# A change to a kernel

A Trainium2 kernel in raw Bass. Each change is traced through the code before it is run; then its result is given, and at the end why.

## The inputs

From the reference program:

~~~python
kernel_name = 'mk_audio_tower_d1_tok_audfeat512_r4_b3d935'
~~~

The reference program's inputs, by name, type and shape:

~~~text
x: float32 [64, 125, 64]
L0_tok_W: float32 [128, 320]
L0_tok_b: float32 [128]
L0_tok_gamma: float32 [128]
L0_tok_beta: float32 [128]
L0_attn_Wq: float32 [128, 128]
L0_attn_bq: float32 [128]
L0_attn_Wk: float32 [128, 128]
L0_attn_bk: float32 [128]
L0_attn_Wv: float32 [128, 128]
L0_attn_bv: float32 [128]
L0_attn_Wo: float32 [128, 128]
L0_attn_bo: float32 [128]
L0_ffn_Wr: float32 [128, 4]
L0_ffn_br: float32 [4]
L0_ffn_Wgate: float32 [4, 128, 4]
L0_ffn_bgate: float32 [4, 4]
L0_ffn_W1: float32 [16, 128, 512]
L0_ffn_W3: float32 [16, 128, 512]
L0_ffn_W2: float32 [16, 512, 128]
~~~

## The kernel

This version passes the check below. Parts that the changes do not touch are left out, as marked.

~~~python
from contextlib import ExitStack
import concourse.bass as bass
import numpy as np
from concourse import mybir
ALU = mybir.AluOpType
ACT = mybir.ActivationFunctionType
AX = mybir.AxisListType
F32 = mybir.dt.float32
F32R = mybir.dt.float32r
BF16 = mybir.dt.bfloat16
I32 = mybir.dt.int32
U32 = mybir.dt.uint32
BATCH, TIME, D_IN = 64, 125, 64
CONTEXT = 5
SEQ = TIME - (CONTEXT - 1)
N_TOK = BATCH * SEQ
D = 128
HEADS, DH = 8, 16
EPS = 1e-5
GROUPS, PER_GROUP = 4, 4
EXPERTS = GROUPS * PER_GROUP
PICKED = 4
HID = 512
HC = HID // 128
TOP_P = 0.9
P = 128
CHUNK_B = 4
CHUNKS = BATCH // CHUNK_B
CHUNK = CHUNK_B * SEQ
ROW_W = D
ROW_ID = D + EXPERTS
ROW = D + EXPERTS + 4
TILE = 512
SUB = TILE // P
CAP = N_TOK + TILE
TILES = (N_TOK * PICKED) // TILE + EXPERTS
LOGITS = GROUPS + EXPERTS
ROWS = 4
assert TILES % ROWS == 0
# ... lines 40 to 50 stand in the diff
def ds(at, n):
    return bass.ds(at, n)
def audio_tower(nc, x_t, conv_w, col_params, row_params, rope_tab, attn_w, route_w, expert_w, out):
    routed = nc.dram_tensor("routed", (EXPERTS * CAP + TILE, ROW), F32, kind="Internal").ap()
    with ExitStack() as ctx:
        def sb(name, shape, dt=F32):
            return ctx.enter_context(nc.sbuf_tensor(name, shape, dt))
        def sem(name):
            return ctx.enter_context(nc.semaphore(name))
# ... lines 60 to 77 left out
        xn_all = sb("xn_all", [P, BATCH * D])
        logits = sb("logits", [SEQ, BATCH, LOGITS])
# ... lines 80 to 89 left out
        xn = sb("xn", [SEQ, 2, D])
        xn2 = sb("xn2", [SEQ, 2, D])
        cm3 = sb("cm3", [P, 2, 3, SEQ])
        q_a = sb("q_a", [P, SEQ])
        q_b = sb("q_b", [P, SEQ])
# ... lines 95 to 101 stand in the diff
        rz = sb("rz", [SEQ, HEADS])
        att = sb("att", [SEQ, 2, HEADS, DH])
        less = sb("less", [SEQ, 160])
        pmax = sb("pmax", [SEQ, R * PROBS])
        first_p = sb("first_p", [SEQ, R * PROBS])
        second_p = sb("second_p", [SEQ, R * PROBS])
        part = sb("part", [SEQ, R * PROBS])
        ratio = sb("ratio", [SEQ, 2, R * PROBS])
        pairs = sb("pairs", [SEQ, R * PROBS, 4, 4])
        tie = sb("tie", [SEQ, 4, 4])
        rank = sb("rank", [SEQ, R * PROBS * 4])
        picks = sb("picks", [SEQ, 2, R, LOGITS])
# ... lines 114 to 123 stand in the diff
        place2 = flat[:, 128:384].rearrange("p (k b e) -> p k b e", k=2, e=EXPERTS)
        by_group = flat[:, 384:448].rearrange("p (k b g) -> p k b g", k=2, g=GROUPS)
        by_pick = flat[:, 448:576].rearrange("p (a k b g) -> p a k b g", a=2, k=2, g=GROUPS)
        slots_f = sb("slots_f", [SEQ, PICKED * R])
        slots = sb("slots", [SEQ, PICKED * R], U32)
        stage = sb("stage", [SEQ, R, ROW])
        tok_id = sb("tok_id", [SEQ, R])
# ... lines 131 to 145 left out
        def in_place_of(name, old, copies, n=TILE):
            at = taken.get(name, 0)
# ... lines 148 to 161 left out
        scores_ps = bank("scores_ps", (P, 2, 512))
        pt_ps = bank("pt_ps", (P, 2, 512))
        proj_ps = bank("proj_ps")
        dve_ps = bank("dve_ps")
# ... lines 166 to 173 stand in the diff
        v_ps = proj_ps[0:SEQ, 3 * SEQ:3 * SEQ + D]
        h_tok_ps, wo_ps, logit_ps = dve_ps[0:SEQ, 0:D], dve_ps[0:SEQ, D:2 * D], dve_ps[0:SEQ, 2 * D:2 * D + LOGITS]
        o_cm_ps = o_ps[:, 0:2 * SEQ].rearrange("p (s i) -> p s i", s=2)
        o_tok_ps = o_ps[0:SEQ, 0:2 * D].rearrange("p (h e) -> p h e", e=32)
        w_in = sem("w_in")
        x_in = [sem(f"x_in{i}") for i in range(4)]
        consts = sem("consts")
# ... lines 181 to 183 left out
        scores_done, scores_read, exp_done = sem("scores_done"), sem("scores_read"), sem("exp_done")
        otr_done, att_ready = sem("otr_done"), sem("att_ready")
        tr3_done, tr3_read = sem("tr3_done"), sem("tr3_read")
        pt_done, pt_read = sem("pt_done"), sem("pt_read")
        proj_done, proj_read = sem("proj_done"), sem("proj_read")
        pv_done, o_read = sem("pv_done"), sem("o_read")
        small_done, small_read = sem("small_done"), sem("small_read")
        mv_ready, ln_link, rstd_ready = sem("mv_ready"), sem("ln_link"), sem("rstd_ready")
        xn_ready, xn2_ready, row_ready = sem("xn_ready"), sem("xn2_ready"), sem("row_ready")
        stats1_done, h1_done, stats2_done, logits_done = sem("stats1_done"), sem("h1_done"), sem("stats2_done"), sem("logits_done")
        rz_done, shift1_done, shift2_done = sem("rz_done"), sem("shift1_done"), sem("shift2_done")
# ... lines 195 to 202 stand in the diff
        rows_in = [sem(f"rows_in{i}") for i in range(ROWS)]
        weights_in = [sem(f"weights_in{i}") for i in range(2)]
        x_done, x_read, gate_done, up_done, silu_done, hid_ready = (
            sem(n) for n in ("x_done", "x_read", "gate_done", "up_done", "silu_done", "hid_ready"))
        x_hi_done, w_hi_done, w_lo_done, hid_done, hid_hi_done = (
            sem(n) for n in ("x_hi_done", "w_hi_done", "w_lo_done", "hid_done", "hid_hi_done"))
# ... lines 209 to 215 stand in the diff
        def need(eng, s, b):
            if isinstance(b, int):
                if b < 0:
                    return
                b = min(b, BATCH - 1)
            eng.wait_ge(s, b + 1)
        def need_step(eng, s, n, first, last):
            if isinstance(n, int):
                if n < first:
# ... lines 225 to 242 stand in the diff
            with eng.Fori(1, TILES // ROWS - 1) as i:
                for u in range(ROWS):
# ... lines 245 to 298 left out
        def _(pool):
# ... lines 300 to 311 left out
            for half in range(2):
# ... lines 313 to 315 left out
                pool.wait_ge(consts, 7 + 2 * half)
                pool.affine_select(out=m, in_=m, compare_op=ALU.is_ge, fill=0.0, base=DH - 1,
                                   pattern=[[DH, 4]], channel_multiplier=-1).then_inc(consts, 1)
                pool.wait_ge(consts, 8 + 2 * half)
# ... lines 320 to 326 stand in the diff
            pool.iota(tok_id[:], pattern=[[SEQ, R]], base=0, channel_multiplier=1,
                      allow_small_or_imprecise_dtypes=True).then_inc(pool_link, 1)
            pool.iota(tile_no[:], pattern=[[1, TILES]], base=0, channel_multiplier=0,
                      allow_small_or_imprecise_dtypes=True).then_inc(pool_link, 1)
            pool.iota(expert_no[:], pattern=[[1, EXPERTS]], base=0, channel_multiplier=0,
                      allow_small_or_imprecise_dtypes=True).then_inc(pool_link, 1)
# ... lines 333 to 337 left out
            pool.iota(pad_rows[:, :, ROW_ID], pattern=[[1, SUB]], base=N_TOK, channel_multiplier=SUB,
                      allow_small_or_imprecise_dtypes=True).then_inc(pool_link, 1)
            pool.wait_ge(pool_link, 13)
            pool.affine_select(out=tie[:], in_=tie[:], compare_op=ALU.is_ge, fill=1e-37, base=0,
                               pattern=[[1, 4], [-1, 4]], channel_multiplier=0).then_inc(pool_link, 1)
            pool.wait_ge(pool_link, 14)
# ... lines 344 to 350 stand in the diff
            pool.wait_ge(tables, 1)
            pool.memset(marker[:], 0.0).then_inc(marked, 1)
            pool.dma_start(routed[EXPERTS * CAP:EXPERTS * CAP + TILE, :].rearrange("(p s) c -> p s c", s=SUB),
                           pad_rows[:]).then_inc(scattered, 16)
            pool.wait_ge(bn_var, 1)
# ... lines 356 to 362 stand in the diff
                    need_step(pool, mv_ready, n, LN_FIRST, LN_LAST)
                    pool.tensor_tensor(var_eps[:, u % 2, a:z], mv[:, u % 2, a:z, 1], eps_t[0:SEQ, a:z], ALU.add).then_inc(ln_link, 1)
                    need_step(pool, ln_link, n, LN_FIRST, LN_LAST)
                    pool.tensor_tensor(rstd[:, u % 2, a:z], var_eps[:, u % 2, a:z], minus_half[0:SEQ, a:z],
                                       ALU.pow).then_inc(rstd_ready, 1)
                if ok(n - 5):
                    need(pool, xn2_ready, n - 5)
                    pool.tensor_copy(xn_all[0:SEQ, ds((n - 5) * D, D)],
                                     xn2[:, (u - 5) % 2, :]).then_inc(row_ready, 1)
# ... lines 372 to 385 stand in the diff
                pool.wait_ge(y_rows_ready, t + 1)
                if since(t, 1):
                    pool.wait_ge(added, t * (16 * SUB))
                mark(ROUTES + t)
# ... lines 390 to 409 left out
        def _(pe):
            pe.wait_ge(w_in, 16 * 7)
            for c in range(CHUNKS):
# ... lines 413 to 418 left out
                for i, rows in ((0, P), (2, P), (4, 64)):
                    src = conv_in[0:rows, c * CHUNK_B * TIME:(c + 1) * CHUNK_B * TIME].rearrange("p (b t) -> p b t", t=TIME)
                    mm = pe.matmul(conv_ps[c % 2][:, 0:CHUNK], conv_sb[0:rows, i // 2, :], src[:, :, i:i + SEQ],
                                   start=(i == 0), stop=(i == 4))
# ... lines 423 to 444 stand in the diff
                    x = cm3[:, (u - 1) % 2, 0, :]
                    pe.matmul(qT_ps, wq_sb, x, start=True, stop=True)
                    pe.matmul(qrT_ps, wqr_sb, x, start=True, stop=True)
                    pe.matmul(vT_ps, wv_sb, x, start=True, stop=True)
                    pe.matmul(v_ps, x, wv_sb, start=True, stop=True).then_inc(proj_done, 1)
                if ok(n - 2):
# ... lines 451 to 458 stand in the diff
                    need(pe, exp_done, n - 1)
                    need(pe, pt_read, n - 2)
                    for h in range(HEADS):
                        mm = pe.transpose(pt_ps[0:SEQ, h // 4, (h % 4) * SEQ:(h % 4 + 1) * SEQ],
                                          probs[:, (u - 1) % 2, h, :], ident[0:SEQ, 0:SEQ])
                    mm.then_inc(pt_done, 1)
                if ok(n - 2):
                    need(pe, o_read, n - 2)
# ... lines 467 to 479 stand in the diff
                todo = [ok(n + 4), ok(n - 4), ok(n - 6)]
                if any(todo):
                    need_step(pe, tr3_read, n - 1, TR3_FIRST, TR3_LAST)
# ... lines 483 to 488 stand in the diff
                    if todo[1]:
                        mm = pe.matmul(wo_ps, cm3[:, (u - 1) % 2, 1, :], wo_sb, start=True, stop=True)
# ... lines 491 to 497 stand in the diff
                pe.matmul(ps, w_h, x_l, start=False, stop=False)
                return pe.matmul(ps, w_l, x_h, start=False, stop=stop)
# ... lines 500 to 502 left out
            def x_transpose(t, u):
# ... lines 504 to 506 left out
                for s in range(SUB):
                    mm = pe.transpose(x_ps[:, s * P:(s + 1) * P], x_rows[:, u % ROWS, s, 0:D], ident[:])
# ... lines 509 to 547 left out
        def _(act):
            act.wait_ge(w_in, 16 * 7)
            for c in range(CHUNKS):
                act.wait_ge(conv_done, c + 1)
# ... lines 552 to 558 stand in the diff
                                         bias=bn[:, 5:6], scale=bn[:, 4:5]).then_inc(h_ready, 1)
                if ok(n - 2):
                    need(act, pv_done, n - 2)
                    need(act, otr_done, n - 4)
                    nc.scalar.activation(o_sb[:, u % 2, :, :], o_cm_ps, ACT.Copy).then_inc(o_read, 1)
                if ok(n - 1):
                    need(act, pt_done, n - 1)
                    need(act, pv_done, n - 3)
                    for half in range(2):
                        cp = nc.scalar.activation(probs_t[:, (u - 1) % 2, 4 * half:4 * half + 4, :],
                                                  pt_ps[0:SEQ, half, 0:4 * SEQ].rearrange("p (h s) -> p h s", s=SEQ),
# ... lines 570 to 577 stand in the diff
                    need(act, proj_done, n + 1)
                    need_step(act, small_done, n - 1, SMALL_FIRST, SMALL_LAST)
                    runs = [ks] if ks[-1] - ks[0] + 1 == len(ks) else [[k] for k in ks]
                    for r in runs:
                        a, z = r[0], r[-1] + 1
                        cp = nc.scalar.activation(cm3[:, u % 2, a:z, :],
# ... lines 584 to 597 stand in the diff
                    act.wait_ge(weights_in[u % 2], loads(t, u, 2))
# ... lines 599 to 601 left out
                nc.scalar.activation(w_hi[:, u % 2, r], w_raw[:, u % 2, r], ACT.Copy).then_inc(w_hi_done, 1)
# ... lines 603 to 636 left out
        def _(dve):
# ... lines 638 to 644 left out
            nc.vector.tensor_tensor(bn[:, 4:5], bn[:, 3:4], gamma_c, ALU.mult).then_inc(bn_link, 1)
            dve.wait_ge(bn_link, 1)
# ... lines 647 to 653 stand in the diff
                if has1 or has2 or has3:
# ... lines 655 to 657 left out
                if has2:
                    h1 = resid[:, ds(n - 5, 1), :].rearrange("p b d -> p (b d)")
                    nc.vector.scalar_tensor_tensor(out=h1, in0=wo_ps, scalar=shift1[:, ds(n - 5, 1)], in1=h1,
                                                   op0=ALU.add, op1=ALU.add).then_inc(h1_done, 1)
                    need(dve, h1_done, n - 5)
# ... lines 663 to 668 stand in the diff
                if has1:
                    need(dve, stats1_done, n + 3)
                need(dve, stats2_done, n - 5)
                if ok(n - 3):
                    nc.vector.reciprocal(rz[:], o_tok_ps[:, :, DH]).then_inc(rz_done, 1)
# ... lines 674 to 679 left out
                if ok(n - 3):
                    need(dve, rz_done, n - 3)
                    need_step(dve, tr3_done, n - 2, TR3_FIRST, TR3_LAST)
                    nc.vector.tensor_tensor(att[:, (u - 3) % 2, :, :], o_tok_ps[:, :, 0:DH],
                                            rz[:].unsqueeze(2).broadcast_to([SEQ, HEADS, DH]),
# ... lines 685 to 698 stand in the diff
                    sh = shift1[:, ds(n + 3, 1)]
                    nc.vector.scalar_tensor_tensor(out=sh, in0=mv[:, p, 0, 0:1], scalar=-1.0, in1=rstd[:, p, 0:1],
                                                   op0=ALU.mult, op1=ALU.mult)
                    nc.vector.tensor_scalar(rstd1[:, p:p + 1], rstd[:, p, 0:1], 1.0, None, ALU.add).then_inc(shift1_done, 1)
# ... lines 703 to 718 left out
                if ok(n + 2):
# ... lines 720 to 723 left out
                    nc.vector.scalar_tensor_tensor(out=q_b[:], in0=qrT_ps, scalar=bqr_c, in1=rope_sb[:, 1, :],
                                                   op0=ALU.add, op1=ALU.mult).then_inc(rope_link, 1)
                    nc.vector.scalar_tensor_tensor(out=v_heads[:, p, :, :],
                                                   in0=vT_ps.unsqueeze(1).broadcast_to([P, 4, SEQ]), scalar=bv_c,
                                                   in1=head_mask[:].unsqueeze(2).broadcast_to([P, 4, SEQ]),
                                                   op0=ALU.add, op1=ALU.mult)
                    nc.vector.tensor_tensor(v_tok[:, (u + 2) % 4, :, 0:DH], v_ps.rearrange("p (h e) -> p h e", e=DH),
# ... lines 731 to 819 stand in the diff
                count[0] += 1
                ins.then_inc(table_link, 1)
                dve.wait_ge(table_link, count[0])
            dve.wait_ge(stage_ready, ROUTES)
            nc.vector.tensor_copy(ends_i[:], next_row[:]).then_inc(ends_ready, 1)
# ... lines 825 to 891 left out
def lay_out(inputs):
# ... lines 893 to 895 left out
    angle = np.arange(SEQ, dtype=np.float32)[None, :] * np.tile(theta, 2 * HEADS)[:, None]
    sign = np.tile(np.repeat(np.array([-1.0, 1.0], np.float32), DH // 2), HEADS)[:, None]
    scale = np.float32(DH ** -0.5)
    gate, up = (a[k].reshape(EXPERTS, P, HC, P) for k in ("L0_ffn_W1", "L0_ffn_W3"))
    down = a["L0_ffn_W2"].reshape(EXPERTS, HC, P, D).transpose(0, 2, 1, 3)
    arrays = {
        "x_t": a["x"].reshape(BATCH * TIME, D_IN).T,
        "conv_w": a["L0_tok_W"].T,
# ... lines 904 to 910 stand in the diff
    }
    return {k: np.ascontiguousarray(v) for k, v in arrays.items()}
# ... lines 913 to 922 left out
~~~

## The check

Each version is built for the chip and then run in the instruction-level simulator with its race detector on. The run must end, and the outputs must be finite and agree with the reference within bounds. A version can fail by a data race, a semaphore race, a deadlock, NaN or inf, wrong values, a read of memory that it has not written, or a refusal by the build. The simulator fills memory that was never written with NaN and refuses most reads of bytes that still belong to an earlier tile.

## Change 1, to the kernel above

~~~diff
--- before.py
+++ after.py
@@ -40,11 +40,12 @@
 R = 8
 ROUTES = BATCH // R
 PROBS = 1 + GROUPS
-LOOP_FIRST = 8
-ROUTE_AT = 6
-ROUTE_LINKS = 28
-LOOPS = 6
-STEP_FIRST, STEP_END = -4, BATCH + R
+ROUTE_BASE = 2 * R - 1
+LOOP_GROUPS = (1, 5)
+STEP_FIRST, STEP_END = -4, ROUTE_BASE + R * (ROUTES + 1)
+EXP_AT, COUNT_AT, PLACE_AT = 1, 4, 5
+SCATTERS = PICKED * R
+PER_STEP = -(-SCATTERS // (R - 1))
 TR3_FIRST, TR3_LAST = -3, BATCH + 4
 SMALL_FIRST, SMALL_LAST = -4, BATCH + 5
 LN_FIRST, LN_LAST = -3, BATCH + 4
@@ -95,7 +96,7 @@
         q_cm = sb("q_cm", [P, 2, SEQ])
         v_heads = sb("v_heads", [P, 2, 4, SEQ])
         v_tok = sb("v_tok", [SEQ, 4, HEADS, 32])
-        row_max = sb("row_max", [SEQ, HEADS])
+        row_low = sb("row_low", [SEQ, 2, HEADS])
         probs = sb("probs", [SEQ, 2, HEADS, SEQ])
         probs_t = sb("probs_t", [SEQ, 2, HEADS, SEQ])
         o_sb = sb("o_sb", [P, 2, 2, SEQ])
@@ -114,10 +115,10 @@
         weigh = sb("weigh", [SEQ, 2, R, LOGITS])
         chosen = sb("chosen", [SEQ, R, LOGITS])
         sel = sb("sel", [SEQ, EXPERTS, R], BF16)
-        before = sb("before", [SEQ, P], BF16)
+        from_here = sb("from_here", [SEQ, P], BF16)
         ones_b = sb("ones_b", [SEQ, P], BF16)
-        no_carry = sb("no_carry", [P, EXPERTS, R])
-        total = sb("total", [P, EXPERTS, R])
+        no_carry = sb("no_carry", [SEQ, EXPERTS, R])
+        sel_upto = sb("sel_upto", [SEQ, EXPERTS, R], BF16)
         next_row = sb("next_row", [P, EXPERTS])
         flat = pairs[:].rearrange("p q i j -> p (q i j)")
         place = flat[:, 0:128].rearrange("p (b e) -> p b e", e=EXPERTS)
@@ -166,8 +167,9 @@
         act_ps = bank("act_ps")
         o_ps = bank("o_ps")
         conv_ps = [proj_ps, dve_ps]
-        prefix_ps = proj_ps[0:SEQ, 0:P].rearrange("p (e b) -> p e b", b=R)
-        total_ps = proj_ps[:, P:2 * P].rearrange("p (e b) -> p e b", b=R)
+        counts_at = 2 * D + LOGITS
+        count_ps = dve_ps[0:SEQ, counts_at:counts_at + EXPERTS * R].rearrange("p (e b) -> p e b", b=R)
+        total_ps = dve_ps[:, counts_at + EXPERTS * R:counts_at + EXPERTS * (R + 1)]
         gate_ps, up_ps = [scores_ps[:, i, :] for i in range(2)], [pt_ps[:, i, :] for i in range(2)]
         x_ps, y_ps, y_tok_ps = act_ps, [o_ps, proj_ps], dve_ps
         qT_ps, qrT_ps, vT_ps = (proj_ps[:, i * SEQ:(i + 1) * SEQ] for i in range(3))
@@ -195,8 +197,12 @@
         eps_set = sem("eps_set")
         tables, pool_link = sem("tables"), sem("pool_link")
         route_link = sem("route_link")
-        less_ready, exps_ready, sel_ready, prefix_done, prefix_read = (
-            sem(n) for n in ("less_ready", "exps_ready", "sel_ready", "prefix_done", "prefix_read"))
+        less_ready, exps_ready, sel_ready, counts_done, counts_read, place_ready = (
+            sem(n) for n in ("less_ready", "exps_ready", "sel_ready", "counts_done", "counts_read", "place_ready"))
+        pairs_ready, picks_ready, shares_ready, weigh_ready, by_group_ready, slots_ready = (
+            sem(n) for n in ("pairs_ready", "picks_ready", "shares_ready", "weigh_ready", "by_group_ready", "slots_ready"))
+        LINKS = {0: 1, 2: 3, 3: 4, 4: 7, 5: 2, 6: 1, 7: 1}
+        links_of = {v: sem(f"route_link{v}") for v in LINKS}
         stage_x, stage_ready, scattered = sem("stage_x"), sem("stage_ready"), sem("scattered")
         ends_ready, pads_in, table_ready, resid_out = sem("ends_ready"), sem("pads_in"), sem("table_ready"), sem("resid_out")
         table_link, hid_free = sem("table_link"), sem("hid_free")
@@ -209,7 +215,7 @@
         y_done, y_read, y_tok_done, w_link, w_link2, ids_ready, y_rows_ready, added, down_done = (
             sem(n) for n in ("y_done", "y_read", "y_tok_done", "w_link", "w_link2", "ids_ready", "y_rows_ready", "added",
                              "down_done"))
-        max_done, rope_link = sem("max_done"), sem("rope_link")
+        low_done, rope_link = sem("low_done"), sem("rope_link")
         marked = sem("marked")
         def ok(b):
             return not isinstance(b, int) or 0 <= b < BATCH
@@ -225,18 +231,21 @@
                     return
                 n = min(n, last)
             eng.wait_ge(s, n - first + 1)
+        def routed_group(g):
+            return not isinstance(g, int) or 0 <= g < ROUTES
         def steps(eng, step, route=None):
-            for n in range(STEP_FIRST, LOOP_FIRST):
-                step(n, n, (n - LOOP_FIRST) // R)
-            with eng.Fori(0, LOOPS) as g:
-                for u in range(R):
-                    step(g * R + (LOOP_FIRST + u), u, g)
-                    if u == ROUTE_AT and route is not None:
-                        route(g)
-            for n in range(LOOP_FIRST + LOOPS * R, STEP_END):
-                step(n, n, (n - LOOP_FIRST) // R)
-                if n % R == ROUTE_AT and route is not None:
-                    route((n - LOOP_FIRST) // R)
+            def run(n, u, g, v):
+                if not isinstance(n, int) or n < BATCH + R:
+                    step(n, u, g, v)
+                if route is not None:
+                    route(g, v)
+            for n in range(STEP_FIRST, ROUTE_BASE + R * LOOP_GROUPS[0]):
+                run(n, n, (n - ROUTE_BASE) // R, (n - ROUTE_BASE) % R)
+            with eng.Fori(*LOOP_GROUPS) as g:
+                for v in range(R):
+                    run(g * R + (ROUTE_BASE + v), ROUTE_BASE + v, g, v)
+            for n in range(ROUTE_BASE + R * LOOP_GROUPS[1], STEP_END):
+                run(n, n, (n - ROUTE_BASE) // R, (n - ROUTE_BASE) % R)
         def tiles(eng, tile):
             for t in range(ROWS):
                 tile(t, t)
@@ -320,7 +329,7 @@
             pool.memset(ones_e[:], 1.0).then_inc(pool_link, 1)
             pool.memset(pad_rows[:], 0.0).then_inc(pool_link, 1)
             pool.memset(tie[:], 0.0).then_inc(pool_link, 1)
-            pool.memset(before[:], 0.0).then_inc(pool_link, 1)
+            pool.memset(from_here[:], -1.0).then_inc(pool_link, 1)
             pool.memset(ones_b[:], 1.0).then_inc(pool_link, 1)
             pool.memset(no_carry[:], 1.0).then_inc(pool_link, 1)
             pool.memset(stage[:, :, ROW_ID + 1:ROW], 0.0).then_inc(pool_link, 1)
@@ -344,7 +353,7 @@
             pool.affine_select(out=tie[:], in_=tie[:], compare_op=ALU.not_equal, fill=1.0, base=0,
                                pattern=[[1, 4], [-1, 4]], channel_multiplier=0).then_inc(pool_link, 1)
             pool.wait_ge(pool_link, 15)
-            pool.affine_select(out=before[:], in_=before[:], compare_op=ALU.is_ge, fill=1.0, base=0,
+            pool.affine_select(out=from_here[:], in_=from_here[:], compare_op=ALU.is_ge, fill=0.0, base=0,
                                pattern=[[-1, P]], channel_multiplier=1).then_inc(pool_link, 1)
             pool.wait_ge(pool_link, 16)
             pool.memset(no_carry[:, :, 0:1], 0.0).then_inc(tables, 1)
@@ -356,7 +365,7 @@
             pool.tensor_scalar(bn[:, 2:3], bn[:, 1:2], EPS, None, ALU.add).then_inc(bn_rstd, 1)
             pool.wait_ge(bn_rstd, 1)
             pool.tensor_tensor(bn[:, 3:4], bn[:, 2:3], minus_half[:, 0:1], ALU.pow).then_inc(bn_rstd, 1)
-            def step(n, u, group):
+            def step(n, u, g, v):
                 ks = [k for k, b in ((0, n + 3), (1, n - 5)) if ok(b)]
                 if ks:
                     a, z = ks[0], ks[-1] + 1
@@ -372,14 +381,18 @@
             def mark(before):
                 pool.wait_ge(marked, before + 1)
                 pool.tensor_tensor(marker[:], eps_t[:, 0:1], eps_t[:, 0:1], ALU.add).then_inc(marked, 1)
-            def route(g):
-                pool.wait_ge(stage_ready, g + 1)
-                mark(g)
-                for b in range(R):
-                    for k in range(PICKED):
-                        pool.indirect_dma_start(
-                            out=routed, out_offset=bass.IndirectOffsetOnAxis(ap=slots[:, k * R + b:k * R + b + 1], axis=0),
-                            in_=stage[:, b, :], in_offset=None).then_inc(scattered, 16)
+            def scatter(g, first, end):
+                if first == 0:
+                    pool.wait_ge(stage_x, g + 1)
+                    pool.wait_ge(stage_ready, g + 1)
+                    mark(g)
+                for i in range(first, end):
+                    pool.indirect_dma_start(
+                        out=routed, out_offset=bass.IndirectOffsetOnAxis(ap=slots[:, i:i + 1], axis=0),
+                        in_=stage[:, i % R, :], in_offset=None).then_inc(scattered, 16)
+            def route(g, v):
+                if routed_group(g - 1) and v > 0:
+                    scatter(g - 1, (v - 1) * PER_STEP, min(v * PER_STEP, SCATTERS))
             steps(pool, step, route)
             pool.wait_ge(resid_out, 16 * (ROUTES + 1))
             def add_rows(t, u):
@@ -423,22 +436,20 @@
                 mm.then_inc(conv_done, 1)
             pe.wait_ge(conv_read, CHUNKS)
             pe.wait_ge(consts, 10)
-            def prefix(g):
+            def counts(g):
                 pe.wait_ge(sel_ready, g + 1)
-                pe.matmul(prefix_ps, before[:, 0:SEQ], sel[:], start=True, stop=True)
-                pe.matmul(total_ps, ones_b[:], sel[:], start=True, stop=True).then_inc(prefix_done, 1)
-                pe.wait_ge(prefix_read, g + 1)
-            def step(n, u, group):
+                pe.matmul(count_ps, ones_b[:, 0:SEQ], sel_upto[:], start=True, stop=False)
+                pe.matmul(count_ps, from_here[:, 0:SEQ], sel[:], start=False, stop=True)
+                pe.matmul(total_ps, ones_b[:], sel_upto[:, :, R - 1], start=True, stop=True).then_inc(counts_done, 1)
+            def step(n, u, g, v):
                 if ok(n):
                     need(pe, proj_read, n)
-                    need(pe, scores_read, n - 1)
+                    need(pe, exp_done, n - 1)
                     for half in range(2):
                         r = slice(64 * half, 64 * half + 64)
                         mm = pe.matmul(scores_ps[0:SEQ, half, 0:4 * SEQ], q_cm[r, u % 2, :],
                                        v_heads[r, u % 2, :, :], start=True, stop=True)
                     mm.then_inc(scores_done, 1)
-                if u % R == ROUTE_AT + 1 and not (isinstance(n, int) and n < LOOP_FIRST):
-                    prefix(group)
                 if ok(n + 2):
                     need_step(pe, tr3_read, n - 1, TR3_FIRST, TR3_LAST)
                     need(pe, proj_read, n + 1)
@@ -451,8 +462,8 @@
                     need(pe, pt_read, n - 2)
                     need(pe, att_ready, n - 3)
                     for h in range(HEADS):
-                        g, s = h % 4, h // 4
-                        mm = pe.matmul(o_cm_ps[32 * g:32 * g + 32, s, :], v_tok[:, (u - 2) % 4, h, :],
+                        q, s = h % 4, h // 4
+                        mm = pe.matmul(o_cm_ps[32 * q:32 * q + 32, s, :], v_tok[:, (u - 2) % 4, h, :],
                                        probs_t[:, u % 2, h, :], start=True, stop=True)
                     mm.then_inc(pv_done, 1)
                 if ok(n - 1):
@@ -467,13 +478,13 @@
                     for s in range(2):
                         mm = pe.transpose(o_ps[0:SEQ, s * D:(s + 1) * D], o_sb[:, u % 2, s, :], ident[:])
                     mm.then_inc(otr_done, 1)
-                group = [(0, n + 3, xn_ready, xn[:, (u + 3) % 2, :]),
+                moved = [(0, n + 3, xn_ready, xn[:, (u + 3) % 2, :]),
                          (1, n - 3, att_ready, att[:, (u - 3) % 2, :, :].rearrange("p h e -> p (h e)")),
                          (2, n - 5, xn2_ready, xn2[:, (u - 5) % 2, :])]
-                group = [g for g in group if ok(g[1])]
-                if group:
+                moved = [m for m in moved if ok(m[1])]
+                if moved:
                     need_step(pe, tr3_read, n - 1, TR3_FIRST, TR3_LAST)
-                    for k, b, ready, src in group:
+                    for k, b, ready, src in moved:
                         need(pe, ready, b)
                         mm = pe.transpose(act_ps[:, k * SEQ:(k + 1) * SEQ], src, ident[0:SEQ, 0:SEQ])
                     mm.then_inc(tr3_done, 1)
@@ -483,6 +494,10 @@
                     need(pe, small_read, n + 3)
                     need(pe, h1_done, n - 5)
                     need(pe, logits_done, n - 7)
+                    if v == PLACE_AT and routed_group(g):
+                        pe.wait_ge(counts_read, g + 1)
+                    if v == COUNT_AT and routed_group(g):
+                        counts(g)
                     if todo[0]:
                         need(pe, h_ready, n + 4)
                         mm = pe.transpose(h_tok_ps, h_cm[:, u % 2, :], ident[:])
@@ -491,7 +506,11 @@
                     if todo[2]:
                         mm = pe.matmul(logit_ps, cm3[:, (u - 1) % 2, 2, :], route_sb[:], start=True, stop=True)
                     mm.then_inc(small_done, 1)
-            steps(pe, step)
+            def route(g, v):
+                if isinstance(g, int) and g == ROUTES - 1 and v == COUNT_AT:
+                    need(pe, logits_done, BATCH - 1)
+                    counts(g)
+            steps(pe, step, route)
             def product(ps, w, x, start, stop):
                 (w_h, w_l), (x_h, x_l) = w, x
                 pe.matmul(ps, w_h, x_h, start=start, stop=False)
@@ -552,7 +571,7 @@
                 nc.scalar.activation(y_all[:, c * CHUNK:(c + 1) * CHUNK], conv_ps[c % 2][:, 0:CHUNK], ACT.Relu,
                                      bias=conv_b).then_inc(conv_read, 1)
             act.wait_ge(bn_ready, 1)
-            def step(n, u, group):
+            def step(n, u, g, v):
                 if ok(n + 4):
                     need_step(act, small_done, n - 2, SMALL_FIRST, SMALL_LAST)
                     nc.scalar.activation(h_cm[:, u % 2, :], y_all[:, ds((n + 4) * SEQ, SEQ)], ACT.Identity,
@@ -570,8 +589,12 @@
                                                   ACT.Copy)
                     cp.then_inc(pt_read, 1)
                 if ok(n):
-                    need(act, scores_read, n)
-                    nc.scalar.activation(probs[:, u % 2, :, :], probs[:, u % 2, :, :], ACT.Exp).then_inc(exp_done, 1)
+                    need(act, low_done, n)
+                    need(act, pt_done, n - 2)
+                    for h in range(HEADS):
+                        ex = nc.scalar.activation(probs[:, u % 2, h, :], scores_ps[0:SEQ, h // 4, (h % 4) * SEQ:(h % 4 + 1) * SEQ],
+                                                  ACT.Exp, bias=row_low[:, u % 2, h:h + 1], scale=-1.0)
+                    ex.then_inc(exp_done, 1)
                 ks = [k for k, b in ((0, n + 3), (1, n - 3), (2, n - 5)) if ok(b)]
                 if ks:
                     need_step(act, tr3_done, n, TR3_FIRST, TR3_LAST)
@@ -584,14 +607,15 @@
                                                   act_ps[:, a * SEQ:z * SEQ].rearrange("p (k s) -> p k s", s=SEQ),
                                                   ACT.Copy)
                     cp.then_inc(tr3_read, 1)
-            def route(g):
-                act.wait_ge(row_ready, g * R + R)
-                act.wait_ge(scattered, g * (16 * PICKED * R) + 16)
-                act.wait_ge(tables, 1)
-                nc.scalar.activation(stage[:, :, 0:D], xn_all[0:SEQ, ds(g * (R * D), R * D)].rearrange("p (b d) -> p b d", d=D),
-                                     ACT.Copy).then_inc(stage_x, 1)
-                act.wait_ge(less_ready, g + 1)
-                nc.scalar.activation(less[:], less[:], ACT.Exp).then_inc(exps_ready, 1)
+            def route(g, v):
+                if v == 0 and routed_group(g - 1):
+                    act.wait_ge(row_ready, g * R)
+                    act.wait_ge(scattered, (g - 1) * (16 * SCATTERS) + 16)
+                    nc.scalar.activation(stage[:, :, 0:D], xn_all[0:SEQ, ds((g - 1) * (R * D), R * D)].rearrange("p (b d) -> p b d", d=D),
+                                         ACT.Copy).then_inc(stage_x, 1)
+                if v == EXP_AT and routed_group(g):
+                    act.wait_ge(less_ready, g + 1)
+                    nc.scalar.activation(less[:], less[:], ACT.Exp).then_inc(exps_ready, 1)
             steps(act, step, route)
             def weights_hi(t, u, q):
                 if q == 0:
@@ -647,7 +671,7 @@
             nc.vector.tensor_tensor(bn[:, 2:3], bn[:, 0:1], bn[:, 4:5], ALU.mult).then_inc(bn_link, 1)
             dve.wait_ge(bn_link, 2)
             nc.vector.tensor_tensor(bn[:, 5:6], beta_c, bn[:, 2:3], ALU.subtract).then_inc(bn_ready, 1)
-            def step(n, u, group):
+            def step(n, u, g, v):
                 p = u % 2
                 x, r2 = (u + 3) % 2, (u - 5) % 2
                 has1, has2, has3 = ok(n + 3), ok(n - 5), ok(n - 7)
@@ -663,6 +687,8 @@
                 if has3:
                     nc.vector.tensor_tensor(logits[:, ds(n - 7, 1), :].rearrange("p b l -> p (b l)"), logit_ps,
                                             route_b, ALU.add).then_inc(logits_done, 1)
+                if v == PLACE_AT and routed_group(g):
+                    read_counts(g)
                 if has2:
                     nc.vector.bn_stats(stat6[:, 1, :], h1).then_inc(stats2_done, 1)
                 need(dve, otr_done, n - 3)
@@ -685,14 +711,10 @@
                                             ALU.mult).then_inc(att_ready, 1)
                 if ok(n):
                     need(dve, scores_done, n)
-                    sc = scores_ps[0:SEQ, :, 0:4 * SEQ].rearrange("p a (h j) -> p a h j", j=SEQ)
-                    mx = row_max[:].rearrange("p (a h) -> p a h", a=2)
-                    nc.vector.tensor_reduce(mx, sc, AX.X, ALU.max).then_inc(max_done, 1)
-                    need(dve, max_done, n)
-                    need(dve, pt_done, n - 2)
-                    nc.vector.tensor_tensor(probs[:, p, :, :].rearrange("p (a h) j -> p a h j", a=2), sc,
-                                            mx.unsqueeze(3).broadcast_to([SEQ, 2, 4, SEQ]),
-                                            ALU.subtract).then_inc(scores_read, 1)
+                    need(dve, exp_done, n - 2)
+                    nc.vector.tensor_reduce(row_low[:, p, :].rearrange("p (a h) -> p a h", a=2),
+                                            scores_ps[0:SEQ, :, 0:4 * SEQ].rearrange("p a (h j) -> p a h j", j=SEQ), AX.X,
+                                            ALU.min).then_inc(low_done, 1)
                 if has1 or has2:
                     need_step(dve, rstd_ready, n, LN_FIRST, LN_LAST)
                 if has1:
@@ -731,89 +753,110 @@
                                             bv_row.rearrange("p (h e) -> p h e", e=DH), ALU.add)
                     need(dve, rope_link, n + 2)
                     nc.vector.tensor_tensor(q_cm[:, p, :], q_a[:], q_b[:], ALU.add).then_inc(proj_read, 1)
-            links = sem("route_step")
-            def route(g):
-                at = [0]
+            def over(x, n=4):
+                return x.unsqueeze(2).broadcast_to([SEQ, R * PROBS, n])
+            prob = less[:].rearrange("p (q i) -> p q i", i=4)
+            def read_counts(g):
+                dve.wait_ge(counts_done, g + 1)
+                nc.vector.tensor_tensor(place.rearrange("p b e -> p e b"), count_ps,
+                                        next_row[0:SEQ, :].unsqueeze(2).broadcast_to([SEQ, EXPERTS, R]), ALU.add).then_inc(place_ready, 1)
+                dve.wait_ge(place_ready, g + 1)
+                nc.vector.tensor_tensor(next_row[:], next_row[:], total_ps, ALU.add).then_inc(counts_read, 1)
+            def route(g, v):
+                if v == 0 and routed_group(g - 1):
+                    to_stage(g - 1)
+                if not routed_group(g) or v not in LINKS:
+                    return
+                links, at = links_of[v], [0]
+                steps_links = LINKS[v]
                 def link(ins):
                     at[0] += 1
                     ins.then_inc(links, 1)
-                    dve.wait_ge(links, g * ROUTE_LINKS + at[0])
-                lg = logits[:, ds(g * R, R), :].rearrange("p b (q i) -> p (b q) i", i=4)
-                prob = less[:].rearrange("p (q i) -> p q i", i=4)
-                def over(x, n=4):
-                    return x.unsqueeze(2).broadcast_to([SEQ, R * PROBS, n])
-                dve.wait_ge(logits_done, g * R + R)
-                link(nc.vector.tensor_reduce(pmax[:], lg, AX.X, ALU.max))
-                nc.vector.tensor_tensor(prob, lg, over(pmax[:]), ALU.subtract).then_inc(less_ready, 1)
-                dve.wait_ge(exps_ready, g + 1)
-                link(nc.vector.tensor_reduce(part[:], prob, AX.X, ALU.add))
-                link(nc.vector.reciprocal(first_p[:], part[:]))
-                link(nc.vector.tensor_tensor(prob, prob, over(first_p[:]), ALU.mult))
-                q4 = [SEQ, R * PROBS, 4, 4]
-                link(nc.vector.tensor_tensor(pairs[:], prob.unsqueeze(2).broadcast_to(q4), prob.unsqueeze(3).broadcast_to(q4),
-                                             ALU.subtract))
-                link(nc.vector.tensor_tensor(pairs[:].rearrange("p q i j -> p q (i j)"), pairs[:].rearrange("p q i j -> p q (i j)"),
-                                             tie[:].rearrange("p i j -> p (i j)").unsqueeze(1).broadcast_to([SEQ, R * PROBS, 16]),
-                                             ALU.is_ge))
-                link(nc.vector.tensor_reduce(rank[:].rearrange("p (q i) -> p q i", i=4), pairs[:], AX.X, ALU.add))
-                nc.vector.tensor_scalar(picks[:, 0, :, :].rearrange("p b l -> p (b l)"), rank[:], 0.0, None, ALU.is_equal)
-                nc.vector.tensor_scalar(picks[:, 1, :, :].rearrange("p b l -> p (b l)"), rank[:], 1.0, None, ALU.is_equal)
-                link(nc.vector.tensor_scalar(chosen[:].rearrange("p b l -> p (b l)"), rank[:], 2.0, None, ALU.is_lt))
-                ch_g = chosen[:, :, 0:GROUPS]
-                ch_e = chosen[:, :, GROUPS:].rearrange("p b (g e) -> p b g e", e=PER_GROUP)
-                nc.vector.tensor_tensor(sel[:].rearrange("p (g e) b -> p g e b", e=PER_GROUP),
-                                        ch_e.rearrange("p b g e -> p g e b"),
-                                        ch_g.rearrange("p b g -> p g b").unsqueeze(2).broadcast_to([SEQ, GROUPS, PER_GROUP, R]),
-                                        ALU.mult).then_inc(sel_ready, 1)
-                flat = weigh[:, 0, :, :].rearrange("p b l -> p (b l)")
-                link(nc.vector.tensor_tensor(flat, less[:], picks[:, 1, :, :].rearrange("p b l -> p (b l)"), ALU.mult))
-                link(nc.vector.tensor_reduce(second_p[:], flat.rearrange("p (q i) -> p q i", i=4), AX.X, ALU.add))
-                link(nc.vector.tensor_tensor(part[:], first_p[:], second_p[:], ALU.add))
-                link(nc.vector.tensor_scalar(part[:], part[:], TOP_P, None, ALU.is_le))
-                link(nc.vector.tensor_tensor(second_p[:], second_p[:], part[:], ALU.mult))
-                link(nc.vector.tensor_tensor(part[:], first_p[:], second_p[:], ALU.add))
-                link(nc.vector.tensor_scalar(part[:], part[:], 1e-9, None, ALU.add))
-                link(nc.vector.reciprocal(pmax[:], part[:]))
-                nc.vector.tensor_tensor(ratio[:, 0, :], first_p[:], pmax[:], ALU.mult)
-                link(nc.vector.tensor_tensor(ratio[:, 1, :], second_p[:], pmax[:], ALU.mult))
-                half = ratio[:].rearrange("p k (b q) -> p k b q", q=PROBS)[:, :, :, 0]
-                link(nc.vector.tensor_scalar(half, half, GROUPS ** -0.5, None, ALU.mult))
-                for k in range(2):
-                    last = nc.vector.tensor_tensor(weigh[:, k, :, :].rearrange("p b (q i) -> p (b q) i", i=4),
-                                                   picks[:, k, :, :].rearrange("p b (q i) -> p (b q) i", i=4),
-                                                   over(ratio[:, k, :]), ALU.mult)
-                link(last)
-                link(nc.vector.tensor_tensor(weigh[:, 0, :, :], weigh[:, 0, :, :], weigh[:, 1, :, :], ALU.add))
-                dve.wait_ge(stage_x, g + 1)
+                    dve.wait_ge(links, g * steps_links + at[0])
+                flat_picks = [picks[:, k, :, :].rearrange("p b l -> p (b l)") for k in range(2)]
+                if v == 0:
+                    lg = logits[:, ds(g * R, R), :].rearrange("p b (q i) -> p (b q) i", i=4)
+                    dve.wait_ge(logits_done, g * R + R)
+                    link(nc.vector.tensor_reduce(pmax[:], lg, AX.X, ALU.max))
+                    nc.vector.tensor_tensor(prob, lg, over(pmax[:]), ALU.subtract).then_inc(less_ready, 1)
+                if v == 2:
+                    dve.wait_ge(exps_ready, g + 1)
+                    link(nc.vector.tensor_reduce(part[:], prob, AX.X, ALU.add))
+                    link(nc.vector.reciprocal(first_p[:], part[:]))
+                    link(nc.vector.tensor_tensor(prob, prob, over(first_p[:]), ALU.mult))
+                    q4 = [SEQ, R * PROBS, 4, 4]
+                    nc.vector.tensor_tensor(pairs[:], prob.unsqueeze(2).broadcast_to(q4), prob.unsqueeze(3).broadcast_to(q4),
+                                            ALU.subtract).then_inc(pairs_ready, 1)
+                if v == 3:
+                    dve.wait_ge(pairs_ready, g + 1)
+                    flat_pairs = pairs[:].rearrange("p q i j -> p q (i j)")
+                    link(nc.vector.tensor_tensor(flat_pairs, flat_pairs,
+                                                 tie[:].rearrange("p i j -> p (i j)").unsqueeze(1).broadcast_to([SEQ, R * PROBS, 16]),
+                                                 ALU.is_ge))
+                    link(nc.vector.tensor_reduce(rank[:].rearrange("p (q i) -> p q i", i=4), pairs[:], AX.X, ALU.add))
+                    nc.vector.tensor_scalar(flat_picks[0], rank[:], 0.0, None, ALU.is_equal)
+                    nc.vector.tensor_scalar(flat_picks[1], rank[:], 1.0, None, ALU.is_equal).then_inc(picks_ready, 1)
+                    link(nc.vector.tensor_scalar(chosen[:].rearrange("p b l -> p (b l)"), rank[:], 2.0, None, ALU.is_lt))
+                    ch_g = chosen[:, :, 0:GROUPS]
+                    ch_e = chosen[:, :, GROUPS:].rearrange("p b (g e) -> p b g e", e=PER_GROUP)
+                    link(nc.vector.tensor_tensor(sel[:].rearrange("p (g e) b -> p g e b", e=PER_GROUP),
+                                                 ch_e.rearrange("p b g e -> p g e b"),
+                                                 ch_g.rearrange("p b g -> p g b").unsqueeze(2).broadcast_to([SEQ, GROUPS, PER_GROUP, R]),
+                                                 ALU.mult))
+                    nc.vector.tensor_tensor_scan(sel_upto[:].rearrange("p e b -> p (e b)"), no_carry[:].rearrange("p e b -> p (e b)"),
+                                                 sel[:].rearrange("p e b -> p (e b)"), 0.0, ALU.mult, ALU.add).then_inc(sel_ready, 1)
+                if v == 4:
+                    dve.wait_ge(picks_ready, g + 1)
+                    flat = weigh[:, 0, :, :].rearrange("p b l -> p (b l)")
+                    link(nc.vector.tensor_tensor(flat, less[:], flat_picks[1], ALU.mult))
+                    link(nc.vector.tensor_reduce(second_p[:], flat.rearrange("p (q i) -> p q i", i=4), AX.X, ALU.add))
+                    link(nc.vector.tensor_tensor(part[:], first_p[:], second_p[:], ALU.add))
+                    link(nc.vector.tensor_scalar(part[:], part[:], TOP_P, None, ALU.is_le))
+                    link(nc.vector.tensor_tensor(second_p[:], second_p[:], part[:], ALU.mult))
+                    link(nc.vector.tensor_tensor(part[:], first_p[:], second_p[:], ALU.add))
+                    link(nc.vector.tensor_scalar(part[:], part[:], 1e-9, None, ALU.add))
+                    nc.vector.reciprocal(pmax[:], part[:]).then_inc(shares_ready, 1)
+                if v == 5:
+                    dve.wait_ge(shares_ready, g + 1)
+                    nc.vector.tensor_tensor(ratio[:, 0, :], first_p[:], pmax[:], ALU.mult)
+                    link(nc.vector.tensor_tensor(ratio[:, 1, :], second_p[:], pmax[:], ALU.mult))
+                    of_groups = ratio[:].rearrange("p k (b q) -> p k b q", q=PROBS)[:, :, :, 0]
+                    link(nc.vector.tensor_scalar(of_groups, of_groups, GROUPS ** -0.5, None, ALU.mult))
+                    for k in range(2):
+                        last = nc.vector.tensor_tensor(weigh[:, k, :, :].rearrange("p b (q i) -> p (b q) i", i=4),
+                                                       picks[:, k, :, :].rearrange("p b (q i) -> p (b q) i", i=4),
+                                                       over(ratio[:, k, :]), ALU.mult)
+                    last.then_inc(weigh_ready, 1)
+                if v == 6:
+                    dve.wait_ge(weigh_ready, g + 1)
+                    nc.vector.tensor_tensor(weigh[:, 0, :, :], weigh[:, 0, :, :], weigh[:, 1, :, :], ALU.add)
+                    dve.wait_ge(counts_read, g + 1)
+                    link(nc.vector.tensor_tensor(place2, picks[:, :, :, GROUPS:],
+                                                 place.unsqueeze(1).broadcast_to([SEQ, 2, R, EXPERTS]), ALU.mult))
+                    nc.vector.tensor_reduce(by_group.rearrange("p k b g -> p (k b g)"),
+                                            place2.rearrange("p k b (g e) -> p (k b g) e", e=PER_GROUP), AX.X,
+                                            ALU.add).then_inc(by_group_ready, 1)
+                if v == 7:
+                    dve.wait_ge(by_group_ready, g + 1)
+                    for gp in range(2):
+                        last = nc.vector.tensor_tensor(by_pick[:, gp, :, :, :], by_group,
+                                                       picks[:, gp, :, 0:GROUPS].unsqueeze(1).broadcast_to([SEQ, 2, R, GROUPS]), ALU.mult)
+                    link(last)
+                    nc.vector.tensor_reduce(slots_f[:], by_pick.rearrange("p a k b g -> p (a k b) g"), AX.X,
+                                            ALU.add).then_inc(slots_ready, 1)
+                assert at[0] == steps_links, (v, at)
+            def to_stage(g):
+                dve.wait_ge(slots_ready, g + 1)
+                dve.wait_ge(tables, 1)
+                dve.wait_ge(scattered, g * (16 * SCATTERS) + 16)
                 nc.vector.tensor_tensor(stage[:, :, ROW_W:ROW_ID].rearrange("p b (g e) -> p b g e", e=PER_GROUP),
                                         weigh[:, 0, :, GROUPS:].rearrange("p b (g e) -> p b g e", e=PER_GROUP),
                                         weigh[:, 0, :, 0:GROUPS].unsqueeze(3).broadcast_to([SEQ, R, GROUPS, PER_GROUP]),
                                         ALU.mult)
                 nc.vector.tensor_copy(stage[:, :, ROW_ID], tok_id[:])
-                link(nc.vector.tensor_scalar(tok_id[:], tok_id[:], float(R * SEQ), None, ALU.add))
-                dve.wait_ge(prefix_done, g + 1)
-                link(nc.vector.tensor_tensor_scan(total[:].rearrange("p e b -> p (e b)"), no_carry[:].rearrange("p e b -> p (e b)"),
-                                                  total_ps.rearrange("p e b -> p (e b)"), 0.0, ALU.mult, ALU.add))
-                pl = place[:].rearrange("p b e -> p e b")
-                link(nc.vector.tensor_tensor(pl, prefix_ps, total[0:SEQ, :, :], ALU.add))
-                link(nc.vector.tensor_tensor(pl, pl, total_ps[0:SEQ], ALU.subtract))
-                last = nc.vector.tensor_tensor(place[:], place[:], next_row[0:SEQ, :].unsqueeze(1).broadcast_to([SEQ, R, EXPERTS]),
-                                               ALU.add)
-                last.then_inc(prefix_read, 1)
-                dve.wait_ge(prefix_read, g + 1)
-                nc.vector.tensor_tensor(next_row[:], next_row[:], total[:, :, R - 1], ALU.add)
-                link(nc.vector.tensor_tensor(place2[:], picks[:, :, :, GROUPS:],
-                                             place[:].unsqueeze(1).broadcast_to([SEQ, 2, R, EXPERTS]), ALU.mult))
-                link(nc.vector.tensor_reduce(by_group[:].rearrange("p k b g -> p (k b g)"),
-                                             place2[:].rearrange("p k b (g e) -> p (k b g) e", e=PER_GROUP), AX.X, ALU.add))
-                for gp in range(2):
-                    last = nc.vector.tensor_tensor(by_pick[:, gp, :, :, :], by_group[:],
-                                                   picks[:, gp, :, 0:GROUPS].unsqueeze(1).broadcast_to([SEQ, 2, R, GROUPS]), ALU.mult)
-                link(last)
-                link(nc.vector.tensor_reduce(slots_f[:], by_pick[:].rearrange("p a k b g -> p (a k b) g"), AX.X, ALU.add))
-                dve.wait_ge(scattered, g * (16 * PICKED * R) + 16)
                 nc.vector.tensor_copy(slots[:], slots_f[:]).then_inc(stage_ready, 1)
-                assert at[0] == ROUTE_LINKS, at
+                dve.wait_ge(stage_ready, g + 1)
+                nc.vector.tensor_scalar(tok_id[:], tok_id[:], float(R * SEQ), None, ALU.add)
             steps(dve, step, route)
             count = [0]
             def link(ins):
@@ -904,7 +947,7 @@
         "col_params": np.stack([a["L0_tok_b"], a["L0_tok_gamma"], a["L0_tok_beta"], a["L0_attn_bq"],
                                 a["L0_attn_bq"][perm], a["L0_attn_bv"]], axis=1),
         "row_params": np.concatenate([a["L0_attn_bv"], a["L0_attn_bo"], a["L0_ffn_br"], a["L0_ffn_bgate"].reshape(-1)]),
-        "rope_tab": np.stack([np.cos(angle) * scale, np.sin(angle) * sign * scale]).astype(np.float32),
+        "rope_tab": np.stack([-np.cos(angle) * scale, -np.sin(angle) * sign * scale]).astype(np.float32),
         "attn_w": np.stack([a["L0_attn_Wq"], a["L0_attn_Wq"][:, perm], a["L0_attn_Wv"], a["L0_attn_Wo"]]),
         "route_w": np.concatenate([a["L0_ffn_Wr"], a["L0_ffn_Wgate"].transpose(1, 0, 2).reshape(D, EXPERTS)], axis=1),
         "expert_w": np.stack([gate, up, down], axis=3).reshape(EXPERTS, P, 3 * HID),
~~~

### Trace

1. Hunks in order.
- Constants: `ROUTE_BASE = 15`, `LOOP_GROUPS = (1, 5)`, `STEP_END = 15 + 8*9 = 87`, `EXP_AT, COUNT_AT, PLACE_AT = 1, 4, 5`, `PER_STEP = 5`.
- Buffers: `row_low` doubled, `from_here` replaces `before`, `sel_upto` replaces `total`, `no_carry` on SEQ partitions.
- PSUM: `count_ps` and `total_ps` move from `proj_ps` to `dve_ps`.
- Semaphores: `counts_done`, `counts_read`, `place_ready`, one link semaphore per phase, `low_done`.
- `steps`: a `run` helper calls `step` only under a condition, and `route(g, v)` on every n.
- Pool: `from_here` mask; scatters spread over v = 1..7.
- PE: `counts` at v = 4; a wait on `counts_read` at v = 5; score matmul waits on `exp_done`; a tail `route`.
- ACT: Exp reads scores from PSUM with bias; stage copy and router Exp moved.
- DVE: min-reduce, `read_counts` inside `step`, phased `route`, `to_stage`.
- Host: rope tables negated.

2. Step numbering. The prologue runs n = -4..22, the loop g = 1..4 gives n = 23..54, the tail 55..86. In the loop u = 15 + v and n = 8g + u, so u and n agree modulo 2 and 4. For dynamic n, `ok` is true; n-7 is at least 16 and n+4 at most 58, so that holds.

3. Softmax by sign. `q_cm` is the sum of two products with negated tables, so the scores are -s. The reduce gives min(-s), and Exp of `scale=-1.0` with that bias gives exp(s - max s). The head index `h // 4`, `h % 4` matches "p (a h)". Values agree.

4. Can PE overwrite scores still being read? ACT waits `low_done` n, so the DVE read is over before the ACT read of those banks. PE waits `exp_done` n-1, on the last of eight Exps. `row_low` slot p is rewritten after `need(dve, exp_done, n - 2)`, and `probs` after `pt_done` n-2. Closed by those waits.

5. Bank `dve_ps`: `counts_at = 276`, count at 276..403, total at 404..419, within 512 fp32. Does a `start=True` break accumulation? `count_ps` is started and finished by two adjacent matmuls before `total_ps` starts. The Trainium skill's PSUM page says `first_mm` clears bits and not data, so the finished counts survive the later start and the transposes.

6. Value of the count: `from_here[k, m]` is -1 for k >= m, else 0. The sum is the inclusive count over sequences minus this sequence's rows from m on, which is the number of earlier picks. `sel_upto` is at most 8, exact in bf16.

7. ACT loses `act.wait_ge(tables, 1)`, which had ordered `tie` and `no_carry` for DVE through `exps_ready`. Are they now unordered at v = 3 of group 0? Pool executes its own `pool.wait_ge(tables, 1)` before its steps, and every `rstd_ready` comes later; DVE waits `need_step(dve, rstd_ready, n, ...)` long before n = 18. That orders both, and PE's mask reads follow through `sel_ready`.

8. Scatter: v = 1..7 covers 0-5 up to 30-32, all 32. `stage` is refilled only at `(g - 1) * 512 + 16` on ACT, and at the like count on DVE in `to_stage`. Those are full totals, and the next group's increments require `stage_x` and `stage_ready`, so no partial count can pass them.

9. Reuse of `pairs`: written at v = 2, last read as pairs by the linked reduce at v = 3, used as `place` at v = 5, and `slots_ready` is waited on before the next group's v = 2. `weigh` is added at v = 6 with no increment of its own, but the following `place2` link on the same strict-FIFO queue is waited on. No fault there.

10. A middle trip of the counts, g = 3: at v = 4, n = 43, PE waits `sel_ready` 4, set by DVE's route at n = 42, and raises `counts_done` to 4. At n = 44 DVE's step calls `read_counts(3)`, raising `counts_read` to 4; PE's step 44 waits for 4 and proceeds. At n = 45 DVE's v = 6 wait `dve.wait_ge(counts_read, g + 1)` needs 4 and has it.

11. The last trips. `run` says `if not isinstance(n, int) or n < BATCH + R:` before `step(n, u, g, v)`, so `step` is called only for n <= 71. Group 6 has v = 5 at n = 15 + 48 + 5 = 68, which runs. Group 7 has v = 0 at n = 71, v = 4 at n = 75 and v = 5 at n = 76. Neither of the last two runs `step`.

12. Who replaces the missing calls for group 7? PE has one: `if isinstance(g, int) and g == ROUTES - 1 and v == COUNT_AT:` waits for the last logits and calls `counts(g)`, so `counts_done` reaches 8. On DVE the only call is `if v == PLACE_AT and routed_group(g): read_counts(g)`, inside `step`. DVE's `route` at v = 5 waits `shares_ready`, then does `ratio` and `weigh`; it does not call `read_counts`.

13. Can `counts_read` reach 8 another way? Its only increment is on the `next_row` add in `read_counts`, and it is a new name, so no unchanged line can raise it. The calls are for g = 0..6: seven increments. At n = 77, g = 7, v = 6, `routed_group(7)` is true and 6 is in `LINKS`, so DVE waits for `counts_read` >= 8 with the value at 7. The `at[0]` asserts count links only and do not notice.

14. Consequence: DVE never reaches `slots_ready` 8, so `to_stage(7)` never runs; Pool waits on `stage_ready` 8, and the table phase, which waits on `stage_ready` for `ROUTES`, never starts.

15. Weighing: races examined in steps 4, 7, 8 and 9 close with printed waits. The missing `read_counts(7)` is certain on every schedule and stops DVE before any output is finished. The bf16 output of the scan is a small build risk; the Trainium skill does not say that it is refused. The forecast is a hang at DVE's wait for `counts_read` 8.

Verdict before the run: it deadlocks (chance of passing: 3 in 100).

### Result

The version deadlocked.

~~~text
DeadlockException: Deadlock detected!
simulate(): machine quiescent with 30 timeline(s) still parked — deadlock:
  core 0 I-1557: parked on SemWait { wait: SyncWait { sync_type: semaphore, id: 166, ant_name: Some("stage_ready"), wait_mode: sem_ge_imm, wait_value: Some(8), wait_reg: None }, receive_overhead_ns: 8 }
  core 0 I-4109: parked on SemWait { wait: SyncWait { sync_type: semaphore, id: 174, ant_name: Some("rows_in0"), wait_mode: sem_ge_imm, wait_value: Some(16), wait_reg: None }, receive_overhead_ns: 29 }
  core 0 I-6076: parked on SemWait { wait: SyncWait { sync_type: semaphore, id: 178, ant_name: Some("weights_in0"), wait_mode: sem_ge_imm, wait_value: Some(16), wait_reg: None }, receive_overhead_ns: 8 }
[cut]
~~~

## Trying a fix

Steps 11 to 14 found it: `stage_ready` parked at 8 is Pool or the table phase, waiting on a DVE stopped at `counts_read` 8. DVE needs a tail `read_counts(7)` matching PE's tail `counts(7)`. The message is cut after `weights_in0`.

~~~diff
--- before.py
+++ after.py
@@ -768,4 +768,6 @@
                 if not routed_group(g) or v not in LINKS:
                     return
+                if isinstance(g, int) and g == ROUTES - 1 and v == PLACE_AT:
+                    read_counts(g)
                 links, at = links_of[v], [0]
                 steps_links = LINKS[v]
~~~

At n = 76 DVE waits for `counts_done` 8, which PE raises at n = 75, and brings `counts_read` to 8 before v = 6. Group 6 still reads inside `step` at n = 68, so no group counts twice. `place` overwrites `pairs` only after the linked reduce of v = 3. The remaining risk is the table and expert phases, which the hang hid; their printed waits follow from `stage_ready` 8. Chance of passing: 88 in 100.

The patched version passed the check.

The run confirms that the missing tail call stopped the program: that call is the only change, and the check passes. The part of the message that is printed does not show the wait on `counts_read`. Of the printed waits on `stage_ready`, only Pool's in `scatter` can be the parked one, not the table phase's: `dve.wait_ge(stage_ready, ROUTES)` is in DVE's own program, after the wait at which DVE stopped. Most lines of the table and expert phases are left out, so the statement in the try that their waits follow from `stage_ready` 8 was not traced; the passing run is what supports it. It does not show the result on a chip, where the patched version was not run. The patch cures the fault and gives up no part of the change. Another way, not run, is to take the `read_counts` call out of `step` and make it from `route` for every group.

## Why change 1 failed

Rule, from the code: a `wait_ge` is met only if the program issues enough increments. Before the change, the prefix read and its increment stood inside DVE's `route(g)`, beside the work that needed them, and `route` ran for every group. The change moved the read into `step`, whose range ends earlier than that of `route`. A chip would hang too: the increment does not exist in the program (not run).

The trace in hindsight. The forecast before the run was right. Steps 11 to 13 decided it and hold, and step 14 foresaw the wait that the message prints. The patched version passed the check with the scan's bf16 output unchanged, which settles step 15's build doubt for this builder, and with the waits of steps 4, 7, 8 and 9 unchanged. No deciding step rested on left-out lines.

To carry over. When a pipelined loop is split into callbacks with different end bounds, count for the last group, engine by engine, every call that raises a semaphore. A tail call added on the producer's engine needs its counterpart on the consumer's, unless a call already there covers that group.
